# A change to a kernel

A Trainium2 kernel in raw Bass. Each change is traced through the code before it is run; then its result is given, and at the end why.

## The inputs

From the reference program:

~~~python
kernel_name = 'mk_early_fusion_d1_tok_img768_r4_15b259'
~~~

The reference program's inputs, by name, type and shape:

~~~text
x: float32 [32, 224, 224, 3]
txt: float32 [32, 77, 192]
L0_tok_W: float32 [192, 768]
L0_tok_b: float32 [192]
L0_tok_cls_token: float32 [1, 1, 192]
L0_tok_pos_embed: float32 [1, 197, 192]
L0_attn_Wq: float32 [192, 192]
L0_attn_bq: float32 [192]
L0_attn_Wk: float32 [192, 192]
L0_attn_bk: float32 [192]
L0_attn_Wv: float32 [192, 192]
L0_attn_bv: float32 [192]
L0_attn_Wo: float32 [192, 192]
L0_attn_bo: float32 [192]
L0_ffn_Wsc: float32 [192, 4]
L0_ffn_bsc: float32 [4]
L0_ffn_W1c: float32 [4, 192, 768]
L0_ffn_b1c: float32 [4, 768]
L0_ffn_W2c: float32 [4, 768, 192]
L0_ffn_b2c: float32 [4, 192]
L0_ffn_Wsu: float32 [192, 4]
L0_ffn_bsu: float32 [4]
L0_ffn_W1u: float32 [4, 192, 768]
L0_ffn_b1u: float32 [4, 768]
L0_ffn_W2u: float32 [4, 768, 192]
L0_ffn_b2u: float32 [4, 192]
~~~

## The kernel

This version passes the check below. Parts that the changes do not touch are left out, as marked.

~~~python
from contextlib import ExitStack
import numpy as np
import concourse.bass as bass
from concourse import mybir
F32 = mybir.dt.float32
BF16 = mybir.dt.bfloat16
F32R = mybir.dt.float32r
U32 = mybir.dt.uint32
ALU = mybir.AluOpType
ACT = mybir.ActivationFunctionType
AX = mybir.AxisListType
P = 128
B = 32
D = 192
NPATCH, NTXT = 196, 77
S = 1 + NPATCH + NTXT
HEADS, HD = 12, 16
JG, GH, SLOT = 3, 4, 32
# ... lines 19 to 21 left out
TL = S - 2 * P
NG = B // 4
KC = 96
EC = 6
EPS = 1e-5
DV = D + 8
BIG = -1e30
SCALE = 0.25
NE = 8
# ... lines 31 to 37 left out
ROWS = 256
# ... lines 39 to 41 left out
DEPTH = 4
TILES = -(-(CT + UT) // DEPTH) * DEPTH
RN = CT * ROWS
# ... lines 45 to 49 left out
RW = RC + 2
GROUP = 3
EARLY = -(-(N - 2 * (N // NG) - NX * (ROWS - 1)) // ROWS)
NOWHERE = 2.0 ** 14
AWAY = 2.0 ** 17
KTH = CT
CONSTS = dict(valid=COLS, ids=COLS, away=COLS, seg=NX * COLS, seg9=NX * UNIT, seg96=NX * FLAT, quarter=4, rank=NX, base=2 * NX,
              kth=KTH, tile=TILES, rows=TILES, lane=1, one=2 * NX)
# ... lines 58 to 65 stand in the diff
HURRIED = {"8": LAST + 7, "9": LAST + 8, "10": LAST + 8, "11": LAST + 9, "12": LAST + 9}
FINAL = {LAST + 7: [use for use in STEADY if use[0] not in ("ATt", "WO", "WOt")] + [("ATt", "8"), ("WO", 4), ("WOt", "8")],
         LAST + 8: [("RK", "12")]}
def item(lag, t):
    if isinstance(lag, str):
        if HURRIED.get(lag) == t:
            return NG - 1
        g, rest = divmod(t - int(lag), 4)
        return g if rest == 0 and 0 <= g < NG - (lag in HURRIED) else None
# ... lines 75 to 78 left out
        for use, lag in FINAL.get(t, uses) if uses is STEADY else uses:
# ... lines 80 to 82 left out
GEN, RND = ordinals(STEADY), ordinals(ROUNDS)
# ... lines 84 to 87 left out
        self.new, self.pre, self.mid, self.at, self.fin, self.end = (item(k, t) for k in range(6))
        self.hurried = t >= LAST + 7
        self.tail = {k: item(str(k), t) for k in (0, 1, 7, 8, 9, 10, 11, 12)}
# ... lines 91 to 93 left out
        self.c, at = {}, 0
# ... lines 95 to 97 left out
        self.before = sb("before", [P, P])
        self.ones = sb("ones", [P, P])
        self.ident = sb("ident", [P, P])
# ... lines 101 to 136 left out
    at = slice(lo - start, hi - start)
# ... lines 138 to 173 left out
        at = GROUP * part + k
# ... lines 175 to 183 left out
def attention(nc, block, sem, H, A, K, rows_d, sorted_d, list_d, out):
    ctx = ExitStack()
    with ctx:
        def sb(name, shape, dt=F32):
            return ctx.enter_context(nc.sbuf_tensor(name, shape, dt))
        def ps(name, shape, dt=F32):
            return ctx.enter_context(nc.psum_tensor(name, shape, dt))
        def sems(name, n):
# ... lines 192 to 198 stand in the diff
        cosw = sb("cosw", [P, 3, 2 * D])
        sinw = sb("sinw", [P, 3, 2 * D])
        base = sb("base", [P, 2, D])
        w_emb = sb("w_emb", [P, EC, D])
        w_qkv = sb("w_qkv", [P, 2, 3 * D + NE])
        w_o = sb("w_o", [P, 2, DV])
        w_oT = sb("w_oT", [KC, 2, 2 * KC + 1])
        w_r = sb("w_r", [P, 3, NE])
# ... lines 207 to 210 left out
        xT = [sb(f"xT{i}", [P, EC, NPATCH + 1]) for i in range(2)]
# ... lines 212 to 218 left out
        ropeA = sb("ropeA", [P, 2, 2 * D])
        ropeB = sb("ropeB", [P, 2, 2 * D])
        rr = sb("rr", [P, 2, 2 * HEADS, SLOT])
        HX = [sb(f"HX{i}", [P, 2, 2 * JG, KW], F32R) for i in range(3)]
        V = [sb(f"V{i}", [P, 2, HEADS, HD + 1]) for i in range(4)]
        nm = sb("nm", [P, 2, HEADS + GH])
        nm1 = sb("nm1", [P, HEADS])
        mT = sb("mT", [HEADS + GH, 2, 2 * P], F32R)
        PT = [sb(f"PT{i}", [P, GH, 438]) for i in range(2)]
        Usb = [sb(f"Usb{i}", [P, JG, S]) for i in range(2)]
        rec = sb("rec", [P, 3, HEADS])
        att = sb("att", [P, 2, D])
        biasb = att
# ... lines 232 to 236 left out
        ropeAt = sb("ropeAt", [P, 2 * D])
        ropeBt = sb("ropeBt", [P, 2 * D])
# ... lines 239 to 241 left out
        slots = sb("slots", [P, 3])
        low, keep, unit = (slots[:, i:i + 1] for i in range(3))
        Vt = [[sb(f"Vt{i}_{k}", [P, HEADS, HD + 1]) for k in range(4)] for i in range(2)]
# ... lines 245 to 257 left out
        R = ps("round_banks", [P, 4, 512])
# ... lines 259 to 265 left out
        tail_in = sems("tail_in", 4)
# ... lines 267 to 273 stand in the diff
        rstd_ready = sems("rstd_ready", 4)
# ... lines 275 to 278 left out
        rr_ready, rrt_ready = sem("rr_ready"), sem("rrt_ready")
# ... lines 280 to 282 left out
        nmax_ready = sem("nmax_ready")
        mrow_in = [sems(f"mrow{j}_in", 2) for j in range(JG)]
# ... lines 285 to 289 left out
        nobody_set, padded = sem("nobody_set"), sem("padded")
# ... lines 291 to 297 stand in the diff
        LN1, LN2, LN1T, LN2T = range(4)
# ... lines 299 to 302 left out
        def lanes(b):
            return slice(SLOT * (b % 4), SLOT * (b % 4) + TL)
        def tok(k):
            return slice(k * P, (k + 1) * P)
# ... lines 307 to 312 left out
        def _(sp):
            def load_x(b):
                sp.dma_start(xT[b % 2][:], A["xT"][b]).then_inc(x_in[b % 2], 16)
            def load_txt(b):
                sp.dma_start(h[b % 8][IMG1:P, 1, :], A["txt"][b, 0:TXT1, :]).then_inc(txt_in[b % 4], 16)
            def load_tail(g):
                for k in range(4):
                    sp.dma_start(ht[g % 4][lanes(k), :], A["txt"][4 * g + k, TXT1:NTXT, :]).then_inc(tail_in[g % 4], 16)
            for t in map(Turn, range(TURNS)):
# ... lines 322 to 365 left out
                if t.tail[9] is not None:
# ... lines 367 to 369 left out
                    sp.wait_ge(g_emptied[bank("WOt", g)], nth("WOt", g))
# ... lines 371 to 373 left out
                if t.end is not None:
# ... lines 375 to 377 left out
                    sp.wait_ge(g_emptied[bank("WO", b)], nth("WO", b))
# ... lines 379 to 382 left out
                if t.mid is not None:
                    b = t.mid
                    sp.wait_ge(g_emptied[bank("MT", b)], nth("MT", b))
                    for w in range(2):
                        q, m = HX[b % 3][HD + w:P:SLOT, 1].bitcast(F32), mT[:, w, :].bitcast(F32)
                        sp.dma_start(q[:, 0, 0:2 * P], m[0:GH, :]).then_inc(mrow_in[0][b % 2], 16)
                        sp.dma_start(q[:, 0:JG, 2 * P:S],
                                     m[HEADS:, 0:JG * SLOT].rearrange("i (j r) -> i j r", r=SLOT)[:, :, 0:TL]).then_inc(mrow_in[0][b % 2], 16)
                    for j in range(1, JG):
                        for w in range(2):
                            q, m = HX[b % 3][HD + w:P:SLOT, 1].bitcast(F32), mT[:, w, :].bitcast(F32)
                            sp.dma_start(q[:, j, 0:2 * P], m[GH * j:GH * j + GH, :]).then_inc(mrow_in[j][b % 2], 16)
# ... lines 395 to 401 left out
            sp.wait_ge(tails_out, 192 * NG)
            sp.wait_ge(padded, 16 * (1 + NX + 2))
            sp.wait_ge(pos_ready, NG + 2)
            sp.sem_inc(H.left, 1)
        @block.tensor
        def _(pe):
# ... lines 408 to 412 left out
            def filled(use, i, mm):
                mm.then_inc(g_filled[bank(use, i)], 1)
            def have(use, i):
                pe.wait_ge(g_emptied[bank(use, i)], nth(use, i))
            def fill_round(use, i):
                if RND[use, i]:
                    last, b = RORDER[RND[use, i] - 1]
                    if last[0] == "S":
# ... lines 421 to 426 stand in the diff
                g = fill(f"E{k}", b)
                cols, m = (slice(0, P), P) if k == 0 else (slice(P, NPATCH + 1), IMG1)
                for c in range(EC):
                    mm = pe.matmul(g[0:m, 0:D], xT[b % 2][:, c, cols], w_emb[:, c, :], start=(c == 0), stop=(c == EC - 1))
                filled(f"E{k}", b, mm)
            def turn_tokens(use, i, src, tiles):
                g = fill(use, i)
                for c in range(2):
                    for k in range(tiles):
                        x = src[:, k, c * KC:(c + 1) * KC] if tiles > 1 else src[:, c * KC:(c + 1) * KC]
                        mm = pe.transpose(g[0:KC, (c * tiles + k) * P:(c * tiles + k + 1) * P], x, ident[:])
# ... lines 438 to 443 left out
            def project_out(b):
                have("AT", b)
                g = fill("WO", b)
                for k in range(2):
                    o = g[:, k * DV:(k + 1) * DV]
                    pe.matmul(o, attT[:, 0, tok(k)], w_o[0:KC + 1, 0, :], start=True, stop=False)
                    mm = pe.matmul(o, attT[0:KC, 1, tok(k)], w_o[0:KC, 1, :], start=False, stop=True)
                filled("WO", b, mm)
            def sum_router():
                for c in range(2):
                    mm = pe.matmul(R[0:KC, 0, 0:NE], K.ones[0:KC, 0:KC], w_r[0:KC, c, :], start=(c == 0), stop=(c == 1))
                mm.then_inc(summed, 1)
            def fold_router():
                pe.wait_ge(centred, 2)
                for c, cols in enumerate((slice(0, KC + 1), slice(KC + 1, 2 * KC + 1))):
                    for k in range(2):
                        mm = pe.matmul(R[0:cols.stop - cols.start, 1, c * NE:(c + 1) * NE], w_oT[:, k, cols], w_rc[:, k, :],
                                       start=(k == 0), stop=(k == 1), skip_group_check=True)
                mm.then_inc(folded, 1)
            def turn_heads(use, i, src, tiles, groups):
                g = fill(use, i)
                for n, j in enumerate(groups):
                    for k in range(tiles):
                        x = src[:, k] if tiles > 1 else src[:]
                        mm = pe.transpose(g[:, (n * tiles + k) * P:(n * tiles + k + 1) * P],
                                          x[:, j * GH:(j + 1) * GH, :].rearrange("p h d -> p (h d)"), ident[:])
                filled(use, i, mm)
            def maxs(b, j):
                fill_round(f"M{j}", b)
                hi, lo = HX[b % 3][:, 0], HX[b % 3][:, 1]
                for k, at in ((1, P), (0, 0)):
                    keys = slice(0, (k + 1) * P)
                    for q, x, n, first in ((hi, lo, SLOT, True), (lo, hi, HD, False)):
                        for i in range(GH):
                            rows = slice(SLOT * i, SLOT * i + n)
                            mm = pe.matmul(R[:, i, at:at + (k + 1) * P], q[rows, j, tok(k)], x[rows, JG + j, keys],
                                           start=first, stop=not first, skip_group_check=True)
                mm.then_inc(r_filled, 1)
            def maxs_tail(b):
# ... lines 483 to 487 left out
                for j in range(JG):
                    for i in range(GH):
                        rows = slice(SLOT * i, SLOT * (i + 1))
                        mm = pe.matmul(R[SLOT * j:SLOT * j + TL, i, 0:S], Qt[b // 4 % 2][rows, j, b % 4, :], lo[rows, JG + j, 0:S],
                                       start=False, stop=True, skip_group_check=True)
                mm.then_inc(r_filled, 1)
            def scores(b, j):
# ... lines 495 to 497 left out
                for klo, qlo, n, at in ((0, 0, S, 0), (P, P, S - P, S), (2 * P - o, 2 * P, TL, 2 * S - P)):
                    m = min(P, KW - klo)
                    for x, q, deep, first in ((lo, hi, SLOT, True), (hi, lo, HD + 2, False)):
                        for i in range(GH):
                            rows = slice(SLOT * i, SLOT * i + deep)
                            mm = pe.matmul(R[0:m, i, at:at + n], x[rows, JG + j, klo:klo + m], q[rows, j, qlo:qlo + n],
                                           start=first, stop=not first, skip_group_check=True)
                mm.then_inc(r_filled, 1)
            def values(b, j):
# ... lines 507 to 509 left out
                for k, (lo, n, at) in enumerate(((0, S, 0), (P, S - P, S), (2 * P, TL, 2 * S - P))):
                    for i in range(GH):
                        v = V[b % 4][:, k, GH * j + i, :] if k < 2 else Vt[b // 4 % 2][b % 4][:, GH * j + i, :]
                        mm = pe.matmul(g[SLOT * i:SLOT * i + HD + 1, lo:S], v, pt[:, i, at:at + n], start=(k == 0), stop=(k == 2),
                                       tile_position=(0, SLOT * i), skip_group_check=True)
                filled(f"PV{j}", b, mm)
            def rank(u):
                pe.wait_ge(oh_ready, u + 1)
                g, n = fill("RK", u), NX * UNIT
                mine = K.OH[:, 0, :, u * UNIT:(u + 1) * UNIT]
                pe.matmul(g[:, 0:n], K.before[:], mine, start=True, stop=True)
                filled("RK", u, pe.matmul(g[:, n:2 * n], K.ones[:], mine, start=True, stop=True))
            def turn_values(use, i, src, cols):
                g = fill(use, i)
                for j in range(JG):
                    mm = pe.transpose(g[:, j * P:(j + 1) * P], src[:, j, cols], ident[:])
                filled(use, i, mm)
            for t in map(Turn, range(TURNS)):
# ... lines 528 to 568 left out
                if t.tail[1] is not None:
                    g = t.tail[1]
                    pe.wait_ge(rrt_ready, g + 1)
# ... lines 572 to 577 left out
                if t.tail[0] is not None:
                    if t.t == 0:
                        pe.wait_ge(consts_in, 16 * len(loads))
# ... lines 581 to 592 left out
                if t.at is not None:
                    have("V0", t.at)
                    have("V1", t.at)
                    have("Vt", t.at // 4)
                    values(t.at, 0)
                if t.fin is not None:
                    have("UT0", t.fin)
                    have("UT1", t.fin)
                    turn_tokens("AT", t.fin, att, 2)
# ... lines 602 to 609 stand in the diff
                if t.pre is not None:
                    pe.wait_ge(rr_ready, 2 * t.pre + 2)
                    turn_heads("KQ0", t.pre, rr, 2, (0, 1))
                    turn_heads("KQ1", t.pre, rr, 2, (2, 3))
                if t.mid is not None:
                    pe.wait_ge(nmax_ready, t.mid + 1)
                    g = fill("MT", t.mid)
                    for k in range(2):
                        mm = pe.transpose(g[0:HEADS + GH, tok(k)], nm[:, k, :], ident[:])
                    filled("MT", t.mid, mm)
                if t.at is not None:
                    scores(t.at, 2)
                if t.tail[0] is not None:
                    project("Vt", t.tail[0], xntT, w_qkv, 0, slice(2 * D, 3 * D + NE))
                if t.pre is not None:
                    turn_heads("KQ2", t.pre, rr, 2, (4, 5))
                if t.fin is not None:
                    project_out(t.fin)
# ... lines 628 to 633 stand in the diff
            act.wait_ge(consts_set, n_set)
            def take(use, i):
# ... lines 636 to 639 left out
            def copy_tokens(use, i, dst, tiles):
                g = take(use, i)
                emptied(use, i, act.activation(dst[0:KC, :, :], g[0:KC, 0:2 * tiles * P].rearrange("p (c t) -> p c t", c=2), ACT.Copy))
            def copy_values(use, i, k):
                g = take(use, i)
                if k == 0:
                    act.wait_ge(std_ready, i + 1)
# ... lines 647 to 652 stand in the diff
            def attended(b, j):
                g = take(f"PV{j}", b)
                emptied(f"PV{j}", b, act.activation(Usb[b % 2][:, j, :], g[:, 0:S], ACT.Copy))
            def copy_heads(b, c):
                g = take(f"KQ{c}", b)[:].rearrange("p (j t) -> p j t", j=2)
                for lo, hi in ((0, 1), (1, 2)) if c == 1 else ((0, 2),):
                    dst, src = HX[b % 3][:, 0, 2 * c + lo:2 * c + hi, 0:2 * P], g[:, lo:hi, :]
                    if 2 * c + lo < JG:
                        ins = act.activation(dst, src, ACT.Copy)
                    else:
# ... lines 663 to 668 stand in the diff
                if t.tail[11] is not None:
                    act.wait_ge(z_ready, t.tail[11] + 1)
                    act.activation(ez[:], z[:], ACT.Exp).then_inc(e_ready, 1)
                if t.pre is not None:
# ... lines 673 to 683 stand in the diff
                        act.wait_ge(tails_copied, 4 * g)
                    src = take("KQt0", g)[:].rearrange("p (j q t) -> p j q t", q=4, t=SLOT)[:, :, :, 0:TL]
                    act.activation(HXt[:, 0, 0:JG], src[:, 0:JG], ACT.Copy)
                    act.activation(HXt[:, 0, JG:4], src[:, JG:4], ACT.Identity, scale=keep, bias=unit).then_inc(tails_rounded, 1)
                    act.activation(Qt[g % 2][:], src[:, 0:JG], ACT.Copy).then_inc(tails_rounded, 1)
# ... lines 689 to 692 left out
                if t.tail[8] is not None and not t.hurried:
                    if t.tail[8]:
                        act.wait_ge(g_filled[bank("WOt", t.tail[8] - 1)], nth("WOt", t.tail[8] - 1))
# ... lines 696 to 701 left out
                if t.fin is not None:
                    if t.fin:
                        act.wait_ge(g_filled[bank("WO", t.fin - 1)], nth("WO", t.fin - 1))
                    copy_tokens("AT", t.fin, attT, 2)
                if t.hurried and t.tail[8] is not None:
                    act.wait_ge(g_filled[bank("WOt", t.tail[8] - 1)], nth("WOt", t.tail[8] - 1))
# ... lines 708 to 711 left out
                if t.mid is not None:
                    if t.mid:
                        for j in range(JG):
                            act.wait_ge(mrow_in[j][(t.mid - 1) % 2], (64 if j == 0 else 32) * ((t.mid - 1) // 2 + 1))
                    g = take("MT", t.mid)
                    act.activation(mT[:, 0, :], g[0:HEADS + GH, 0:2 * P], ACT.Copy).then_inc(m_rounded, 1)
                if t.at is not None:
                    weights(t.at, 2)
                if t.tail[0] is not None:
# ... lines 721 to 723 left out
                    act.activation(by_token[:, UNIT * g + UNIT - 1, :], src[:, D:DV], ACT.Copy, scale=stdt[:]).then_inc(scores_in, 1)
# ... lines 725 to 731 left out
        def _(pool):
            for x in (nm, *ht):
                pool.memset(x[:], 0.0).then_inc(zeroed, 1)
            for x in HX:
                pool.memset(x[:, :, JG:2 * JG, S:KW].bitcast(F32), 0.0).then_inc(zeroed, 1)
# ... lines 737 to 756 left out
            def root_stdt(g):
                if g:
                    pool.wait_ge(g_emptied[bank("Vt", g - 1)], nth("Vt", g - 1))
                pool.wait_ge(rstd_ready[LN1T], g + 1)
                pool.tensor_tensor(stdt[:], veps[:, LN1T, 0:1], rstd[:, LN1T, 0:1], ALU.mult).then_inc(stdt_ready, 1)
            def causal(b, j):
                x, o = PT[(JG * b + j) % 2], SLOT * (b % 4)
                pool.wait_ge(exps, JG * b + j + 1)
                for at in (0, S):
# ... lines 766 to 771 stand in the diff
                    pool.wait_ge(g_filled[bank("KQ2", b - 1)], nth("KQ2", b - 1))
# ... lines 773 to 780 left out
            for t in map(Turn, range(TURNS)):
# ... lines 782 to 789 left out
                if t.end is not None:
# ... lines 791 to 796 stand in the diff
                send(t.t, 1)
# ... lines 798 to 803 stand in the diff
                if t.at is not None:
                    causal(t.at, 1)
                if t.pre is not None:
                    rope_add(t.pre, 1)
                    b = t.pre
                    if t.tail[1] is not None:
# ... lines 810 to 815 stand in the diff
                if t.tail[0] is not None:
                    g = t.tail[0]
                    pool.wait_ge(g_emptied[bank("QKt", g)], nth("QKt", g))
                    if g:
                        pool.wait_ge(g_filled[bank("KQt1", g - 1)], nth("KQt1", g - 1))
                    pool.tensor_tensor(rrt[:, :, 0:HD], ropeAt[:].rearrange("p (h d) -> p h d", d=HD),
                                       ropeBt[:].rearrange("p (h d) -> p h d", d=HD), ALU.add).then_inc(rrt_added, 1)
                    pool.wait_ge(rrt_added, g + 1)
                    pool.tensor_copy(rrt[:, :, HD:SLOT], rrt[:, :, 0:HD]).then_inc(rrt_ready, 1)
# ... lines 825 to 835 left out
        def _(dve):
            for x in V:
                dve.memset(x[:], 1.0).then_inc(consts_set, 1)
            for i in range(2):
                for k in range(4):
                    dve.memset(Vt[i][k][:], 0.0).then_inc(vt_zeroed, 1)
# ... lines 842 to 847 left out
            dve.tensor_tensor(base[:], base[:], biasb[:], ALU.add).then_inc(base_set, 1)
            dve.tensor_copy(identb[:], ident[:]).then_inc(consts_set, 1)
            dve.wait_ge(consts_in, 16 * len(loads))
            dve.tensor_copy(tmask[:], tmask_f[:]).then_inc(consts_set, 1)
# ... lines 852 to 857 left out
            dve.memset(R[:, :, 3 * P:512], 0.0).then_inc(consts_set, 1)
            dve.wait_ge(base_set, 1)
            dve.wait_ge(vt_zeroed, 8)
            for i in range(2):
                for k in range(4):
                    dve.memset(Vt[i][k][lanes(k), :, HD:HD + 1], 1.0).then_inc(consts_set, 1)
            dve.wait_ge(consts_set, n_set)
            def take(use, i):
                dve.wait_ge(g_filled[bank(use, i)], nth(use, i))
# ... lines 867 to 886 stand in the diff
                g = take(f"KQ{c}", b)[:].rearrange("p (j t) -> p j t", j=2)
                dve.wait_ge(heads_rounded, JG * b + c + 1)
                js = slice(2 * c, 2 * c + 2)
# ... lines 890 to 912 left out
            def finish_scores(x, by):
# ... lines 914 to 916 left out
                dve.scalar_tensor_tensor(x, x, by, w_r[:, 2, :], ALU.mult, ALU.add).then_inc(scores_done, 1)
# ... lines 918 to 925 left out
            def rotate(use, i, k, a, b):
                g = take(use, i)
                pair = lambda x: x.rearrange("p (m two) -> p m two", two=2)
                dve.tensor_tensor(a, g[:, 0:2 * D], cosw[:, k, :], ALU.mult)
                emptied(use, i, dve.tensor_tensor(pair(b), pair(g[:, 0:2 * D])[:, :, ::-1], pair(sinw[:, k, :]), ALU.mult))
# ... lines 931 to 966 left out
            def position(u):
                pmax, mine, n = K.pmax[:, cols(u), :], K.OH[:, 0, :, cols(u)], NX * UNIT
                over_c = lambda x: bc(x.rearrange("p (e a) -> p e a", a=1), per_unit)
                dve.wait_ge(oh_ready, u + 1)
                dve.tensor_tensor(K.key[:, :, cols(u)], mine, bc(pmax[:, :, 0].rearrange("p (a c) -> p a c", a=1), per_unit), ALU.mult)
                then(dve.reciprocal(mx[:], pmax))
                dve.tensor_tensor(K.meta[:, :, cols(u), 0].rearrange("p s c -> p c s"), pmax, mx[:], ALU.mult)
                g = take("RK", u)
                then(dve.tensor_tensor_scan(flat(run_[:]), C["seg9"], g[:, n:2 * n], 0.0, ALU.mult, ALU.add))
                then(dve.tensor_tensor(flat(rk[:]), flat(run_[:]), g[:, n:2 * n], ALU.subtract))
                emptied("RK", u, dve.tensor_tensor(flat(rk[:]), flat(rk[:]), g[:, 0:n], ALU.add))
                dve.wait_ge(g_emptied[bank("RK", u)], nth("RK", u))
                then(dve.tensor_tensor(rk[:], rk[:], over_c(K.cnt[:]), ALU.add))
                then(dve.tensor_tensor(rk[:], rk[:], mine, ALU.mult))
                then(dve.tensor_tensor(K.cnt[:], K.cnt[:], run_[:, :, UNIT - 1], ALU.add))
                then(dve.tensor_reduce(posf[:], rk[:].rearrange("p e c -> p c e"), AX.X, ALU.add))
                dve.tensor_tensor(K.pos[:, 0, cols(u)], posf[:], C["away"][:, cols(u)], ALU.add).then_inc(pos_ready, 1)
            def pads():
                for half in range(2):
                    dve.tensor_scalar(K.padpos[:, half, :], K.cnt[:], float(half * P), C["lane"], ALU.add, ALU.add).then_inc(pos_ready, 1)
            def early_tiles():
                then(dve.tensor_tensor(K.counts[:, 0:NX], K.cnt[:], C["base"][:, 0:NX], ALU.subtract))
                then(dve.tensor_scalar(K.counts[:, 0:NX], K.counts[:, 0:NX], float(1 - ROWS), None, ALU.add))
                count_tiles(dve, K, then, NX)
                dve.tensor_scalar(K.skip[:, 0:NX], K.nt[:, 0:NX], -float(ROWS), float(RN), ALU.mult, ALU.add)
                dve.memset(K.used[:], 0.0)
                then(dve.tensor_tensor_scan(K.first[:, 0:NX], C["one"][:, 0:NX], K.nt[:, 0:NX], 0.0, ALU.mult, ALU.add))
                place_tiles(dve, K, then, NX, 0, EARLY, K.past[:], K.past[:], K.tex[:], 0)
                then(dve.tensor_scalar(K.first[:, 0:NX], K.first[:, 0:NX], float(EARLY), None, ALU.min))
                dve.tensor_copy(K.used[:, 0:1], K.first[:, 0:1])
                then(dve.tensor_tensor(K.used[:, 1:NX], K.first[:, 1:NX], K.first[:, 0:NX - 1], ALU.subtract))
            for t in map(Turn, range(TURNS)):
                if t.t == 0:
                    aggr(LN1T, 1, norm_tail(0))
                if t.t == 0:
                    dve.wait_ge(summed, 1)
                    for c in range(2):
                        dve.scalar_tensor_tensor(w_rc[:, c, :], R[0:KC, 0, 0:NE], -1.0 / D, w_r[0:KC, c, :], ALU.mult, ALU.add).then_inc(centred, 1)
                    dve.wait_ge(centred, 2)
                    dve.tensor_copy(w_qkv[0:KC, :, 3 * D:3 * D + NE], w_rc[:]).then_inc(centred, 1)
                if t.t == 2:
                    dve.wait_ge(later_in, 16 * len(later))
                    dve.wait_ge(folded, 1)
                    for c in range(2):
                        dve.tensor_copy(w_o[0:KC + 1 - c, c, D:DV], R[0:KC + 1 - c, 1, c * NE:(c + 1) * NE]).then_inc(router_set, 1)
                    for kind in range(2):
                        dve.tensor_copy(K.meta[:, kind, :, 1], C["ids"]).then_inc(late_set, 1)
                    dve.tensor_copy(K.cnt[:], C["base"][:, 0:NX]).then_inc(late_set, 1)
                    dve.wait_ge(late_set, n_late)
                if t.end is not None:
# ... lines 1017 to 1022 left out
                    emptied("WO", b, dve.tensor_tensor(x, o[:, :, 0:D], x, ALU.add))
                if t.tail[9] is not None:
                    g = take("WOt", t.tail[9])
                    x = ht[t.tail[9] % 4]
                    dve.wait_ge(scores_in, 9 * t.tail[9] + 1)
# ... lines 1028 to 1034 stand in the diff
                    stats(LN2, 0, h[b % 8][:, 0, :])
                    aggr(LN2, 2, stats(LN2, 1, h[b % 8][:, 1, :]))
                if t.tail[9] is not None:
                    g = t.tail[9]
                    dve.wait_ge(g_emptied[bank("WOt", g)], nth("WOt", g))
# ... lines 1040 to 1042 left out
                if t.end is not None:
# ... lines 1044 to 1046 left out
                    dve.wait_ge(rstd_ready[LN2], b + 1)
                    for k in range(2):
                        finish_scores(by_token[:, col_of(b) + k, :], rstd[:, LN2, k:k + 1])
                    scale(LN2, 0, xn2[b % 2][:, 0, :], h[b % 8][:, 0, :])
                    scale(LN2, 1, xn2[b % 2][:, 1, :], h[b % 8][:, 1, :]).then_inc(xn2_ready, 1)
                if t.new is not None:
                    b = t.new
                    if b >= 8:
                        dve.wait_ge(rows_out[b % 2], stored(b - 8))
                    g = take("E0", b)
                    emptied("E0", b, dve.tensor_tensor(h[b % 8][:, 0, :], g[:, 0:D], base[:, 0, :], ALU.add))
# ... lines 1058 to 1064 stand in the diff
                    rotate("QK0", t.pre, 0, ropeA[:, 0, :], ropeB[:, 0, :])
                if t.fin is not None:
                    b = t.fin
                    if b:
                        dve.wait_ge(g_filled[bank("AT", b - 1)], nth("AT", b - 1))
                    for k in range(2):
                        divide(f"UT{k}", b, k, att[:, k, :])
                if t.pre is not None:
                    if t.pre:
                        dve.wait_ge(rr_ready, 2 * t.pre)
                    rotate("QK1", t.pre, 1, ropeA[:, 1, :], ropeB[:, 1, :])
# ... lines 1076 to 1082 stand in the diff
                    emptied("E1", b, dve.tensor_tensor(h[b % 8][0:IMG1, 1, :], g[0:IMG1, 0:D], base[0:IMG1, 1, :], ALU.add))
                    dve.wait_ge(txt_in[b % 4], 16 * (b // 4 + 1))
# ... lines 1085 to 1093 left out
                if t.mid is not None:
                    b = t.mid
# ... lines 1096 to 1105 stand in the diff
                    if t.tail[7]:
                        dve.wait_ge(g_filled[bank("ATt", t.tail[7] - 1)], nth("ATt", t.tail[7] - 1))
                    divide("UTt", t.tail[7], 2, attt[:])
                if t.tail[10] is not None:
                    dve.wait_ge(scores_done, finished)
# ... lines 1111 to 1118 stand in the diff
                if t.mid is not None:
                    g = take("MT", t.mid)
                    dve.wait_ge(m_rounded, t.mid + 1)
                    emptied("MT", t.mid, dve.tensor_tensor(mT[:, 1, :], g[0:HEADS + GH, 0:2 * P], mT[:, 0, :].bitcast(F32), ALU.subtract))
                if t.new is not None:
                    b = t.new
                    if t.pre is not None:
                        dve.wait_ge(g_filled[bank("X", t.pre)], nth("X", t.pre))
# ... lines 1127 to 1147 stand in the diff
        self.number = self.n if isinstance(quad, int) else None
        self.opens = self.number is None or self.number == 0
        self.closes = self.number is None or self.number == STATIC - 1
    def before(self, k):
# ... lines 1152 to 1179 left out
def tiles(eng, body, load_last, finish):
# ... lines 1181 to 1183 left out
    last = load_last(eng)
# ... lines 1185 to 1191 left out
def experts(nc, block, sem, H, A, K, rows_d, sorted_d, list_d, out):
    ctx = ExitStack()
    with ctx:
        def sb(name, shape, dt=F32):
            return ctx.enter_context(nc.sbuf_tensor(name, shape, dt))
# ... lines 1197 to 1201 left out
        T = sb("T", [P, NX])
# ... lines 1203 to 1232 left out
        X = [sb(f"X{i}", [P, 2, RW]) for i in range(DEPTH)]
        late = [sb(f"late_X{i}", [P, 2, RW]) for i in range(DEPTH)]
        base = [sb(f"base_rows{i}", [P, 2, D]) for i in range(DEPTH)]
# ... lines 1236 to 1463 left out
        def _(pe):
            def turn(t):
# ... lines 1466 to 1472 left out
                for k in range(2):
                    pe.transpose(xt_ps[:, k * P:(k + 1) * P], x[:, k, 0:P], eye[:])
                    mm = pe.transpose(xt_ps[:, ROWS + k * P:ROWS + (k + 1) * P], x[:, k, D - P:D], eye[:])
                mm.then_inc(xt_filled, 1)
            def up(t):
                for f in range(FC):
# ... lines 1479 to 1487 left out
                    for k, (w, cols, x) in enumerate(products):
                        mm = pe.matmul(h_ps[f % 3][:, 0:ROWS], w[t.par][:, cols], x, start=(k == 0), stop=(k == len(products) - 1))
                    mm.then_inc(h_filled, 1)
            def down(t, k):
# ... lines 1492 to 1496 left out
                for f in range(FC):
                    mm = pe.matmul(y_ps[t.par][:, k * D:(k + 1) * D], Gl[t.par][:, f, k * P:(k + 1) * P],
# ... lines 1499 to 1680 left out
                done(dve.tensor_tensor(rk[:], rk[:], by_e(C["base"][:, NX:2 * NX]), ALU.add))
# ... lines 1682 to 1687 left out
                done(dve.tensor_tensor(counts[:, 0:NX], K.cnt[:], C["base"][:, 0:NX], ALU.subtract))
# ... lines 1689 to 1745 left out
def build(nc, A, out):
    ctx = ExitStack()
    with ctx:
        K = Routed(lambda name, shape, dt=F32: ctx.enter_context(nc.sbuf_tensor(name, shape, dt)))
        sem = lambda name: ctx.enter_context(nc.semaphore(name))
        H = Handed(sem)
        rows_d = nc.dram_tensor("rows_d", [B, S, RC], F32).ap()
        sorted_d = nc.dram_tensor("sorted_d", [NX * RN + ROWS, RW], F32).ap()
        list_d = nc.dram_tensor("list_d", [ROWS + NX * RN, 2], F32).ap()
        block = ctx.enter_context(nc.Block())
# ... lines 1756 to 1762 stand in the diff
    x = a["x"].reshape(B, side, pp, side, pp, 3).transpose(0, 5, 2, 4, 1, 3).reshape(B, EC, P, NPATCH)
    xT = np.zeros((B, P, EC, NPATCH + 1), np.float32)
    xT[:, :, :, 1:] = x.transpose(0, 2, 1, 3)
# ... lines 1766 to 1772 stand in the diff
    o["slots"] = np.concatenate([np.where(first, -1.0, 0.0), np.where(sums, 0.0, 1.0), np.where(sums, 1.0, 0.0)], 1).astype(np.float32)
    inv = (1.0 / np.float32(10000.0) ** (np.arange(D // 2, dtype=np.float32) * np.float32(2.0) / np.float32(D))).astype(np.float32)
    ang = (np.concatenate([np.arange(2 * P), 2 * P + np.arange(P) % SLOT]).astype(np.float32)[:, None] * inv[None, :]).astype(np.float32)
    cos = np.repeat(np.cos(ang).astype(np.float32), 2, 1)
    sin = np.repeat(np.sin(ang).astype(np.float32), 2, 1) * np.tile(np.float32([-1, 1]), D // 2)
    tiles = lambda t: np.ascontiguousarray(np.tile(t, (1, 2)).reshape(3, P, 2 * D).transpose(1, 0, 2)).astype(np.float32)
    o["cosw"], o["sinw"] = tiles(cos), tiles(sin)
    pos = np.zeros((2 * P, D), np.float32)
# ... lines 1781 to 1795 left out
    w_r, b_r = (np.concatenate([a[f"L0_ffn_{x}{k}"] for k in "cu"], -1) for x in ("Ws", "bs"))
# ... lines 1797 to 1800 left out
    u, at = col // UNIT, col % UNIT
    tail = at == UNIT - 1
    valid = ~tail | (lane % SLOT < TL)
    ids = np.where(tail, (4 * u + lane // SLOT) * S + 2 * P + lane % SLOT, (4 * u + at // 2) * S + at % 2 * P + lane)
    c = dict(valid=valid, ids=np.where(valid, ids, 0), away=np.where(valid, 0.0, AWAY), seg=np.tile(col > 0, (P, NX)),
             seg9=np.tile(np.arange(UNIT) > 0, (P, NX)), seg96=np.tile(np.arange(FLAT) > 0, (P, NX)),
             quarter=lane // SLOT == np.arange(4)[None, :], rank=np.tile(NX - np.arange(NX), (P, 1)),
             base=np.tile(np.concatenate([RN * np.arange(NX), ROWS + RN * np.arange(NX)]), (P, 1)), kth=np.tile(ROWS * np.arange(KTH), (P, 1)),
# ... lines 1809 to 1833 left out
~~~

## The check

Each version is built for the chip and then run in the instruction-level simulator with its race detector on. The run must end, and the outputs must be finite and agree with the reference within bounds. A version can fail by a data race, a semaphore race, a deadlock, NaN or inf, wrong values, a read of memory that it has not written, or a refusal by the build. The simulator fills memory that was never written with NaN and refuses most reads of bytes that still belong to an earlier tile.

## Change 1, to the kernel above

~~~diff
--- before.py
+++ after.py
@@ -58,8 +58,8 @@
 CWIDTH = sum(CONSTS.values())
 STEADY = [("PV1", 4), ("PV2", 4), ("X", 1), ("E0", 0), ("V0", 1), ("V1", 1), ("QK0", 1), ("UT0", 4), ("UT1", 4), ("QK1", 1),
           ("KQt0", "1"), ("KQt1", "1"), ("E1", 0), ("XTt", "0"), ("ATt", "8"), ("UTt", "7"), ("PV0", 3),
-          ("AT", 4), ("RK", "12"), ("QKt", "0"), ("KQ0", 1), ("KQ1", 1), ("MT", 2), ("Vt", "0"), ("KQ2", 1), ("WO", 4),
-          ("WOt", "8")]
+          ("AT", 4), ("QKt", "0"), ("KQ0", 1), ("KQ1", 1), ("MT", 2), ("Vt", "0"), ("KQ2", 1), ("WO", 4),
+          ("WOt", "8"), ("RK", "12")]
 ROUNDS = [("M0", 2), ("S0", 3), ("M1", 2), ("S1", 3), ("M2", 2), ("T", 2), ("S2", 3)]
 TURNS = 4 * (NG - 1) + 12 + 1
 LAST = 4 * (NG - 1)
@@ -192,7 +192,6 @@
             return [sem(f"{name}{i}") for i in range(n)]
         ident, by_token, C = K.ident, K.by_token, K.c
         identb = sb("identb", [P, P], BF16)
-        masks = sb("masks_f", [P, P])
         tmask_f = sb("tmask_f", [P, TL])
         capped = sb("capped", [P, GH, 2, P])
         tmask = sb("tmask", [P, TL], BF16)
@@ -267,7 +266,7 @@
         g_filled = sems("g_filled", 4)
         g_emptied = sems("g_emptied", 4)
         r_filled, r_emptied = sem("r_filled"), sem("r_emptied")
-        capped_set, capped_read = sem("capped_set"), sem("capped_read")
+        copied_apart, capped_set, capped_read = sem("copied_apart"), sem("capped_set"), sem("capped_read")
         steps = sem("steps")
         var_ready = sems("var_ready", 4)
         veps_ready = sems("veps_ready", 4)
@@ -291,7 +290,7 @@
         z_ready, e_ready, oh_ready, pos_ready = sem("z_ready"), sem("e_ready"), sem("oh_ready"), H.pos_ready
         stage_set, pad_set = sem("stage_set"), sem("pad_set")
         first = ((w_emb, "w_emb"), (base, "base"), (biasb, "biasb"), (ident, "ident"))
-        loads = ((w_r, "w_r"), (w_oT, "w_oT"), (w_qkv, "w_qkv"), (cosw, "cosw"), (sinw, "sinw"), (masks, "masks"), (tmask_f, "tmask"), (slots, "slots"))
+        loads = ((w_r, "w_r"), (w_oT, "w_oT"), (w_qkv, "w_qkv"), (cosw, "cosw"), (sinw, "sinw"), (tmask_f, "tmask"), (slots, "slots"))
         later = ((w_o, "w_o"), (K.before, "before"), (K.consts, "rconsts"))
         n_set = 4 + 4 + 2 + 2 + 8 + 2
         n_late = 3
@@ -421,6 +420,8 @@
                         pe.wait_ge(exps, JG * b + int(last[1]) + 1)
                     else:
                         pe.wait_ge(r_emptied, 4 * b + 1 + ("M0", "M1", "M2", "T").index(last))
+                        if last != "T":
+                            pe.wait_ge(copied_apart, JG * b + int(last[1]) + 1)
             def embed(b, k):
                 if k == 0:
                     pe.wait_ge(x_in[b % 2], 16 * (b // 2 + 1))
@@ -602,8 +603,6 @@
                 if t.hurried and t.tail[8] is not None:
                     have("UTt", t.tail[8])
                     turn_tokens("ATt", t.tail[8], attt, 1)
-                if t.tail[12] is not None and not t.hurried:
-                    rank(t.tail[12])
                 if t.tail[0] is not None:
                     have("XTt", t.tail[0])
                     project("QKt", t.tail[0], xntT, w_qkv, 0, slice(0, 2 * D))
@@ -628,6 +627,8 @@
                 if t.tail[8] is not None:
                     have("ATt", t.tail[8])
                     project("WOt", t.tail[8], atttT, w_o, 0, slice(0, DV))
+                if t.tail[12] is not None and not t.hurried:
+                    rank(t.tail[12])
         @block.scalar
         def _(act):
             act = nc.scalar
@@ -647,6 +648,12 @@
                 col = UNIT * (i // 4) + 2 * (i % 4) + k
                 act.activation(by_token[:, col, :], g[:, D:DV], ACT.Copy, scale=std[:, i % 2, k:k + 1]).then_inc(scores_in, 1)
                 emptied(use, i, act.activation(V[i % 4][:, k, :, 0:HD], g[:, 0:D].rearrange("p (h d) -> p h d", d=HD), ACT.Copy))
+            def copy_apart(b, j):
+                if j or b:
+                    act.wait_ge(capped_read, JG * b + j)
+                act.wait_ge(r_filled, RND[f"M{j}", b] + 1)
+                blocks = R[:, :, 0:3 * P].rearrange("p h (r k) -> p h r k", k=P)
+                act.activation(capped[:], blocks[:, :, 0:3:2, :], ACT.Copy).then_inc(copied_apart, 1)
             def weights(b, j):
                 act.wait_ge(r_filled, RND[f"S{j}", b] + 1)
                 act.activation(PT[(JG * b + j) % 2][:], R[:, :, 0:438], ACT.Exp, scale=SCALE).then_inc(exps, 1)
@@ -663,6 +670,8 @@
                         ins = act.activation(dst, src, ACT.Identity, scale=keep, bias=unit)
                 ins.then_inc(heads_rounded, 1)
             for t in map(Turn, range(TURNS)):
+                if t.mid is not None:
+                    copy_apart(t.mid, 0)
                 if t.fin is not None:
                     attended(t.fin, 1)
                     attended(t.fin, 2)
@@ -673,11 +682,15 @@
                     copy_tokens("X", t.pre, xnT, 2)
                 if t.at is not None:
                     weights(t.at, 0)
+                if t.mid is not None:
+                    copy_apart(t.mid, 1)
                 if t.pre is not None:
                     copy_values("V0", t.pre, 0)
                     copy_values("V1", t.pre, 1)
                 if t.at is not None:
                     weights(t.at, 1)
+                if t.mid is not None:
+                    copy_apart(t.mid, 2)
                 if t.tail[1] is not None:
                     g = t.tail[1]
                     if g:
@@ -766,6 +779,10 @@
                     pool.affine_select(x[:, :, at:at + P], x[:, :, at:at + P], [[0, GH], [1, P]], ALU.is_ge, 0.0, base=0, channel_multiplier=-1)
                 pool.affine_select(x[:, :, 2 * S - P:438], x[:, :, 2 * S - P:438], [[0, GH], [1, TL]], ALU.is_ge, 0.0, base=o,
                                    channel_multiplier=-1).then_inc(masked, 1)
+            def cap(b, j):
+                pool.wait_ge(copied_apart, JG * b + j + 1)
+                x = capped[:].rearrange("p h r k -> p (h r) k")
+                pool.affine_select(x, x, [[0, 2 * GH], [-1, P]], ALU.is_ge, BIG, base=0, channel_multiplier=1).then_inc(capped_set, 1)
             def rope_add(b, k):
                 pool.wait_ge(g_emptied[bank(f"QK{k}", b)], nth(f"QK{k}", b))
                 if b and k == 0:
@@ -791,6 +808,8 @@
                     root(LN2, t.end, 2)
                 if t.tail[9] is not None:
                     root(LN2T, t.tail[9], 1)
+                if t.mid is not None:
+                    cap(t.mid, 0)
                 send(t.t, 0)
                 if t.at is not None:
                     causal(t.at, 0)
@@ -798,6 +817,8 @@
                 if t.t == 0:
                     root(LN1T, 0, 1)
                     root_stdt(0)
+                if t.mid is not None:
+                    cap(t.mid, 1)
                 if t.pre is not None:
                     rope_add(t.pre, 0)
                 send(t.t, 2)
@@ -810,6 +831,8 @@
                         pool.wait_ge(g_emptied[bank("KQt0", t.tail[1])], nth("KQt0", t.tail[1]))
                         pool.wait_ge(g_emptied[bank("KQt1", t.tail[1])], nth("KQt1", t.tail[1]))
                     pool.tensor_copy(HX[b % 3][:, :, :, 2 * P:S], HXt[:, :, :, b % 4, :].bitcast(F32)).then_inc(tails_copied, 1)
+                if t.mid is not None:
+                    cap(t.mid, 2)
                 if t.new is not None:
                     root(LN1, t.new, 2)
                     root_std(t.new)
@@ -867,20 +890,16 @@
                 return G[bank(use, i)]
             def emptied(use, i, ins):
                 ins.then_inc(g_emptied[bank(use, i)], 1)
-            def reduce_max(b, j):
+            def in_slots(j):
+                return slice(GH * j, GH * j + GH)
+            def reduce_middle(b, j):
                 dve.wait_ge(r_filled, RND[f"M{j}", b] + 1)
+                dve.tensor_reduce(nm1[:, in_slots(j)], R[:, :, P:2 * P], AX.X, ALU.max, negate=True).then_inc(r_emptied, 1)
+            def reduce_capped(b, j):
                 if j == 0 and b:
                     dve.wait_ge(g_filled[bank("MT", b - 1)], nth("MT", b - 1))
-                x = nm[:, :, 0:HEADS].rearrange("p k (j h) -> p h k j", h=GH)[:, :, :, j]
-                x1 = nm1[:].rearrange("p (j h) -> p h j", h=GH)[:, :, j]
-                blocks = R[:, :, 0:3 * P].rearrange("p h (r k) -> p h r k", k=P)
-                if j or b:
-                    dve.wait_ge(capped_read, JG * b + j)
-                dve.tensor_tensor(capped[:], blocks[:, :, 0:3:2, :],
-                                  masks[:].rearrange("p (a b k) -> p a b k", a=1, b=1).broadcast_to([P, GH, 2, P]), ALU.add).then_inc(capped_set, 1)
-                dve.tensor_reduce(x1, blocks[:, :, 1, :], AX.X, ALU.max, negate=True).then_inc(r_emptied, 1)
                 dve.wait_ge(capped_set, JG * b + j + 1)
-                dve.tensor_reduce(x, capped[:], AX.X, ALU.max, negate=True).then_inc(capped_read, 1)
+                dve.tensor_reduce(nm[:, :, in_slots(j)].rearrange("p k h -> p h k"), capped[:], AX.X, ALU.max, negate=True).then_inc(capped_read, 1)
             def rest(dst, hi, g):
                 return dve.scalar_tensor_tensor(dst, hi.bitcast(F32), low, g, ALU.mult, ALU.add)
             def rest_heads(b, c):
@@ -1028,7 +1047,7 @@
                     add_scores(by_token[:, UNIT * t.tail[9] + UNIT - 1, :], g[:, D:DV])
                     emptied("WOt", t.tail[9], dve.tensor_tensor(x[:], g[:, 0:D], x[:], ALU.add))
                 if t.mid is not None:
-                    reduce_max(t.mid, 0)
+                    reduce_middle(t.mid, 0)
                 if t.end is not None:
                     b = t.end
                     dve.wait_ge(g_emptied[bank("WO", b)], nth("WO", b))
@@ -1058,7 +1077,8 @@
                     dve.wait_ge(g_emptied[bank("E0", b)], nth("E0", b))
                     stats(LN1, 0, h[b % 8][:, 0, :])
                 if t.mid is not None:
-                    reduce_max(t.mid, 1)
+                    reduce_capped(t.mid, 0)
+                    reduce_middle(t.mid, 1)
                 if t.pre is not None:
                     if t.pre:
                         dve.wait_ge(rr_ready, 2 * t.pre - 1)
@@ -1076,7 +1096,8 @@
                 if t.tail[1] is not None:
                     rest_tails(t.tail[1])
                 if t.mid is not None:
-                    reduce_max(t.mid, 2)
+                    reduce_capped(t.mid, 1)
+                    reduce_middle(t.mid, 2)
                 if t.new is not None:
                     b = t.new
                     g = take("E1", b)
@@ -1096,10 +1117,16 @@
                     dve.wait_ge(r_filled, RND["T", b] + 1)
                     rows = slice(0, JG * SLOT)
                     dve.tensor_reduce(nm[rows, 0, HEADS:], R[rows, :, 0:S], AX.X, ALU.max, negate=True).then_inc(r_emptied, 1)
+                    reduce_capped(b, 2)
                     x = nm[:, 1, 0:HEADS]
                     dve.wait_ge(r_emptied, 4 * b + 3)
                     dve.wait_ge(capped_read, JG * b + JG)
                     dve.tensor_tensor(x, nm1[:], x, ALU.min).then_inc(nmax_ready, 1)
+                if t.tail[0] is not None:
+                    g = t.tail[0]
+                    if g:
+                        dve.wait_ge(rrt_ready, g)
+                    rotate("QKt", g, 2, ropeAt[:], ropeBt[:])
                 if t.hurried and t.tail[12] == NG - 2:
                     position(t.tail[12])
                 if t.tail[7] is not None:
@@ -1111,8 +1138,6 @@
                     soften(t.tail[10])
                 if t.tail[11] is not None:
                     choose(t.tail[11])
-                if t.tail[12] is not None and not (t.hurried and t.tail[12] == NG - 2):
-                    position(t.tail[12])
                 if t.pre is not None:
                     rest_heads(t.pre, 0)
                     rest_heads(t.pre, 1)
@@ -1127,21 +1152,18 @@
                     dve.wait_ge(rstd_ready[LN1], b + 1)
                     scale(LN1, 0, xn[:, 0, :], h[b % 8][:, 0, :])
                     scale(LN1, 1, xn[:, 1, :], h[b % 8][:, 1, :]).then_inc(xn_ready, 1)
-                if t.tail[12] == NG - 1:
-                    pads()
-                if t.t == 4 * (NG - 3) + 13:
-                    early_tiles()
-                if t.tail[0] is not None:
-                    g = t.tail[0]
-                    if g:
-                        dve.wait_ge(rrt_ready, g)
-                    rotate("QKt", g, 2, ropeAt[:], ropeBt[:])
                 g = (t.t + 1) // 4
                 if t.t % 4 == 3 and g < NG:
                     aggr(LN1T, 1, norm_tail(g))
                     scale_tail(g)
                 if t.pre is not None:
                     rest_heads(t.pre, 2)
+                if t.tail[12] is not None and not (t.hurried and t.tail[12] == NG - 2):
+                    position(t.tail[12])
+                if t.tail[12] == NG - 1:
+                    pads()
+                if t.t == 4 * (NG - 3) + 13:
+                    early_tiles()
 class Tile:
     def __init__(self, quad, i):
         self.quad, self.i, self.n, self.par = quad, i, quad * DEPTH + i, i % 2
@@ -1756,7 +1778,7 @@
         attention(nc, block, sem, H, A, K, rows_d, sorted_d, list_d, out)
         experts(nc, block, sem, H, A, K, rows_d, sorted_d, list_d, out)
     return nc
-IN_NAMES = ["xT", "txt", "ident", "masks", "tmask", "slots", "cosw", "sinw", "base", "biasb", "w_emb", "w_qkv", "w_o", "w_oT", "w_r", "rconsts", "before", "experts"]
+IN_NAMES = ["xT", "txt", "ident", "tmask", "slots", "cosw", "sinw", "base", "biasb", "w_emb", "w_qkv", "w_o", "w_oT", "w_r", "rconsts", "before", "experts"]
 def layout(I):
     a = {k: np.asarray(v) for k, v in I.items()}
     side, pp = 14, 16
@@ -1766,7 +1788,6 @@
     o = {"xT": xT, "txt": a["txt"]}
     o["ident"] = np.eye(P, dtype=np.float32)
     i = np.arange(P)
-    o["masks"] = np.where(i[None, :] > i[:, None], BIG, 0.0).astype(np.float32)
     o["tmask"] = np.where(i[None, :TL] > i[:, None] % SLOT, BIG, 0.0).astype(np.float32)
     row = i[:, None] % SLOT
     first, sums = row < HD, (row >= HD) & (row < HD + 2)
~~~

### Trace

1. Hunks in order.
 - STEADY: `("RK","12")` moves from after AT to the end, so the G bank numbering shifts.
 - `masks_f` is removed from SBUF, `loads`, IN_NAMES and layout.
 - New semaphore `copied_apart`.
 - PE `fill_round`: an extra wait after an M round. `rank` moves to the end of the turn.
 - ACT: new `copy_apart(b, j)` from R to `capped`, called at three places.
 - Pool: new `cap(b, j)`, an affine_select in place on `capped`, at three places.
 - DVE: `reduce_max` splits into `reduce_middle` (R to nm1) and `reduce_capped` (capped to nm). QKt's rotate moves earlier. `position`, `pads` and `early_tiles` move to the end.

2. STEADY and `rank`. RK has lag "12", so outside the hurried turns it falls in turns with t mod 4 = 0, together with WOt and, up to t = 28, QKt and Vt. PE's last steps in such a turn are KQ2, WO, WOt, RK, which matches the new list. With RK as number n, WO is n-2, WOt is n-1, and the next turn's PV1, PV2, X, E0 are n+1 to n+4. Over four banks PV2 follows WO, X follows WOt and E0 follows RK. DVE empties WO and WOt at the head of the next turn, from fills already made, and RK in `position` at the end of its own turn. Nothing there needs PV2 or E0 first. The hurried turn LAST+8 takes its own list in FINAL. LAST+7 - 12 is not a multiple of 4, so RK is absent from that turn. These orders agree.

3. Removing `masks`. `consts_in` is compared with `16 * len(loads)`, which shrinks with the tuple. `n_set` counts `consts_set` increments, none of which came from this load. No printed line still reads `masks`. Closed.

4. Values of the mask. `[[0, 2 * GH], [-1, P]]` with `channel_multiplier=1` keeps p - k >= 0 and otherwise puts BIG, matching the old mask of k > p. The block at columns 0:128 is query tile 0 with keys 0:128; the block at 256:384 is tile 1 with keys 128:256. Both are diagonal. The middle block 128:256 is tile 1 against earlier keys and needs no mask. `nm[:, :, in_slots(j)]` rearranged to [P, 4, 2] fits the reduction of [P, 4, 2, 128]. `capped` is in SBUF, so Pool may use it. ACT fills it before Pool reads it, through `copied_apart`.

5. R refills. After M_j, PE waits for `r_emptied` 4b+1+j and for `copied_apart` 3b+j+1, so both readers are covered. A further question: `reduce_middle` and `copy_apart` both wait on `r_filled`, and both read banks of R. The Trainium skill's PSUM page counts two engines reading one bank and quadrant at once as a collision. No printed wait puts ACT's read before or after DVE's, so this remains a possible fault, dependent on timing and on how the detector treats two reads.

6. Waits around `capped`, j = 0 and 1. `act.wait_ge(capped_read, JG * b + j)` guards the single buffer. For (b, 0) the value 3b comes from the previous turn's `reduce_capped(b-1, 2)`. For (b, 1) ACT waits for 3b+1, raised by `reduce_capped(b, 0)`, which DVE issues after the E0 statistics. Pool's `cap(b, 0)` sits after `root(LN2, ...)`, so DVE's LN2 wait can be met before it. ACT has copied X and done `weights(at, 0)` by then, so S0 can be released and M1 filled. PE's placement of M1 is in lines left out; on the printed lines these two close.

7. j = 2. `copy_apart(b, 2)` waits for `capped_read` >= 3b+2, raised only by `reduce_capped(b, 1)`. ACT's order in one turn is `weights(t.at, 1)`, `copy_apart(t.mid, 2)`, then `if t.tail[1] is not None:` with the copies of KQt0 into HXt and `.then_inc(tails_rounded, 1)`. DVE's order is `rotate("QK1", ...)`, `if t.tail[1] is not None: rest_tails(t.tail[1])`, then `reduce_capped(t.mid, 1)` and `reduce_middle(t.mid, 2)`. Does `rest_tails` need ACT's later tail copies?

8. The body of `rest_tails` is left out. The printed helper is `rest(dst, hi, g)`, which reads `hi.bitcast(F32)`, the rounded high part. Its counterpart for heads opens with `take(f"KQ{c}", b)` and `dve.wait_ge(heads_rounded, JG * b + c + 1)`. For tails the high part is `HXt[:, 0]`, written by ACT in exactly the block that raises `tails_rounded`. Forming the remainder therefore requires this turn's ACT copies, and the passing version, being free of races, must order that read behind them.

9. Turns by hand. tail[1] = g holds at t = 4g+1, and mid is t-2.
 - t = 1: g = 0 and mid is absent, so no `copy_apart` runs and the turn goes through.
 - t = 2 to 4: mid = 0 to 2 and tail[1] is absent, so `reduce_capped(b, 1)` is reached and `capped_read` ends at 9.
 - t = 5: g = 1 and mid = 3. DVE performs `reduce_capped(3, 0)`, giving 10, and later reaches `rest_tails(1)`, which needs ACT's KQt copies of g = 1. ACT passes `weights(at, 1)` (at = 2) and enters `copy_apart(3, 2)`, which waits for 3*3+2 = 11. The eleventh increment is `reduce_capped(3, 1)`, behind `rest_tails(1)` on DVE. ACT's KQt copies are behind `copy_apart(3, 2)` on ACT.

10. Can another engine break it? `capped_read` has one source, DVE. ACT's queue is strict FIFO on the Trainium skill's PSUM page, so the tail copies cannot overtake the blocked wait. DVE is likewise FIFO, so `reduce_capped(3, 1)` cannot overtake `rest_tails(1)`. Pool's `cap(3, 1)` may already have run; its `capped_set` does not raise `capped_read`. The old code had no such ACT wait, so ACT reached its tail copies regardless of DVE's third reduction.

11. Remaining places. The earlier QKt rotate precedes the Vt-side work, and its `rrt_ready` wait is on g from four turns back. Outside the hurried turns, `position`, last in the turn, waits on `oh_ready` from the previous turn's `choose` (lag 11 against 12) and on PE's final fill. These give no earlier failure.

12. Weighing. The unordered ACT and DVE reads of R are a possible bank conflict. The cycle at t = 5 between ACT's `copy_apart(3, 2)` and DVE's `rest_tails(1)` is met on every schedule, given that the remainder reads HXt's rounded part. The forecast is a run that stops with ACT and DVE waiting on each other.

Verdict before the run: it deadlocks (chance of passing: 6 in 100).

### Result

The version failed with a data race.

~~~text
PsumBankConflict: PSUM bank conflict (core 0): Activation READ(round_banks) and the earlier DVE READ(round_banks) both use PSUM bank 0, partitions 0-31, and nothing orders them: the earlier instruction is DVE instruction #70 and engine Activation is only synchronized with DVE instructions through #66.
Prior Instruction I-14043 : DVE TensorReduce wait:S[r_filled]>=1 out=[dt.float32@nm1_set:[[12, 128], [1, 4]]] in=[dt.float32@round_banks_set+128:[[2048, 128], [512, 4], [1, 128]]] op=AluOpType.max axis=AxisListType.X negate=True  update:S[r_emptied]++1
Current Instruction I-10132 : ACT Activation wait:S[r_filled]>=1 out=[dt.float32@capped_set:[[1024, 128], [1, 1024]]] in=[dt.float32@round_banks_set:[[2048, 128], [256, 8], [1, 128]], 0, 1, 0] func=ActivationFunctionType.Copy  update:S[copied_apart]++1
~~~

## Trying a fix

Step 5 found it: DVE #70, `reduce_middle`, and ACT's `copy_apart` both follow only `r_filled`; ACT knows DVE through #66. `r_emptied` at 4b+j+1 orders every j, adding no DVE stage for j = 1, 2. Step 9's cycle, behind it, is cut by placing `rest_tails` after `reduce_middle(t.mid, 2)`.

~~~diff
--- before.py
+++ after.py
@@ -653,4 +653,5 @@
                     act.wait_ge(capped_read, JG * b + j)
                 act.wait_ge(r_filled, RND[f"M{j}", b] + 1)
+                act.wait_ge(r_emptied, 4 * b + j + 1)
                 blocks = R[:, :, 0:3 * P].rearrange("p h (r k) -> p h r k", k=P)
                 act.activation(capped[:], blocks[:, :, 0:3:2, :], ACT.Copy).then_inc(copied_apart, 1)
@@ -1094,9 +1095,9 @@
                         dve.wait_ge(rr_ready, 2 * t.pre)
                     rotate("QK1", t.pre, 1, ropeA[:, 1, :], ropeB[:, 1, :])
-                if t.tail[1] is not None:
-                    rest_tails(t.tail[1])
                 if t.mid is not None:
                     reduce_capped(t.mid, 1)
                     reduce_middle(t.mid, 2)
+                if t.tail[1] is not None:
+                    rest_tails(t.tail[1])
                 if t.new is not None:
                     b = t.new
~~~

ACT now reads a round's banks only after DVE's middle reduction has ended, and PE still waits for both readers. DVE raises `capped_read` to 3b+2 before it needs ACT's tail copies, so the cycle at t = 5 is open. The main risk is a further wait cycle through left-out lines, such as Pool's `send` against the later `position`, or PE's placement of M2. No count or space changes; a pass is likelier than not. Chance of passing: 76 in 100.

The patched version passed the check.

The pass confirms that the unordered pair was the only fault in the way once the tail order had also changed. The patch cures it; the middle reduction and ACT's copy lose their overlap. The `rest_tails` hunk rests on that function's left-out body and no run tested it alone, so step 9's cycle is not proven. "adding no DVE stage for j = 1, 2" is false: the copy now also waits for `reduce_middle(b, j)`. The patched version was not run on a chip.

## Why change 1 failed

The deciding rule, on the Trainium skill's PSUM page, is that two engines may not use one bank and quadrant together, disjoint columns and two reads included. Before the change both reads of an M round were DVE's, so one engine's queue kept them apart. On a chip the harm comes where the reads overlap: that page measured `PSUM_COLLISION` and wrong read data for ScalarE with VectorE reads.

The trace in hindsight. Step 5 found the pair and its missing order, then left it as "a possible fault, dependent on timing and on how the detector treats two reads". The rule above settles reads against reads, and a race detector needs a missing order, not an overlap in time.

Step 12 put the cycle, which it held only on a premise about the remainder, ahead of the unordered reads. By step 9's own count the cycle comes at t = 5, with mid = 3; the unordered reads come at t = 2, with mid = 0, on every schedule. Comparing those two turns would have given the bank conflict as the first failure.

No run reached the cycle: the first stopped earlier, and the patched version had both hunks. It is likely real if `rest_tails` needs ACT's rounded tails, since `copy_apart(3, 2)` waits for `capped_read` 11. In the patched version `reduce_capped(3, 1)` raises that count, and `reduce_middle(3, 2)` raises `r_emptied` to the 15 of the new wait, both ahead of `rest_tails(1)`, so the cycle cannot form there.

To carry over. When a change moves part of a PSUM read to another engine, check that waits, direct or through another engine, order the two engines' accesses to each bank and quadrant, even with disjoint columns and no write. Rank two suspected faults by the first turn in which each can occur.
